# A change to a kernel

A Trainium2 kernel in raw Bass. Each change is traced through the code before it is run; then its result is given, and at the end why.

## The inputs

From the reference program:

~~~python
kernel_name = 'mk_gnn_resnorm_d2_gnn_r8_069c86'
~~~

The reference program's inputs, by name, type and shape:

~~~text
x: float32 [1250, 512]
src: int32 [21250]
dst: int32 [21250]
L0_gnn_W: float32 [512, 512]
L0_gnn_a: float32 [1024, 1]
L0_gnn_base_w: float32 [512, 512]
L0_gnn_spline_w: float32 [512, 512, 8]
L1_gnn_W1: float32 [512, 512]
L1_gnn_b1: float32 [512]
L1_gnn_W2: float32 [512, 512]
L1_gnn_b2: float32 [512]
L1_gnn_gamma: float32 [512]
L1_gnn_beta: float32 [512]
~~~

## The kernel

This version passes the check below. Parts that the changes do not touch are left out, as marked.

~~~python
import concourse.bass as bass
from concourse import mybir
from contextlib import ExitStack
F32 = mybir.dt.float32
R32 = mybir.dt.float32r
F16 = mybir.dt.float16
U16 = mybir.dt.uint16
I32 = mybir.dt.int32
ALU = mybir.AluOpType
ACT = mybir.ActivationFunctionType
AX = mybir.AxisListType
N = 1250
F = 512
P = 125
J = N // P
FT = F // 128
E = 21250
KC = E // P
CPB = KC // J
SLACK = 2
NB = 6
CH = 3
W = 418
NP = CH * W
EROWS = 85
EH = KC // EROWS
NS = 8
GRID_STEP = 2.0 / 5
GRID_0 = -3 * GRID_STEP - 1.0
SLOPE = 0.2
ABSENT = 1e30
EPS = 1e-5
HALF = J // 2
HW = HALF * P
STEPS = FT * (NS + 1)
SILU = -1
STEP_ORDER = [(0, SILU), (1, SILU)] + [(it, c) for it in range(FT) for c in range(-1, NS)
                                       if c != SILU or it > 1]
IOTA = N + 2 * P
def at_least(eng, sem, value):
    if isinstance(value, int) and value <= 0:
        return
    eng.wait_ge(sem, value)
class CountingSemaphores:
    def __init__(self, sem, kind):
        self.onehot_ready = sem(kind + "_onehot_ready")
        self.chunks_summed = sem(kind + "_chunks_summed")
        self.block_taken = sem(kind + "_block_taken")
        self.staged = sem(kind + "_staged")
        self.turned = sem(kind + "_turned")
        self.turn_taken = sem(kind + "_turn_taken")
        self.masked = sem(kind + "_masked")
        self.max_ready = sem(kind + "_max_ready")
def pipeline(steps, *parts):
    for slot in range(-max(lead for lead, _ in parts), steps):
        for lead, part in parts:
            if 0 <= slot + lead < steps:
                part(slot + lead)
def gnn_kernel(nc, x, src, dst, W0, a0, base_w, spline_w, W1, b1, W2, b2, gamma, beta, out):
    ctx = ExitStack()
    with ctx:
        def keep(name, shape, dt):
            return ctx.enter_context(nc.sbuf_tensor(name, shape, dt))
        def region(name, size, *lives):
            made = []
            for life in lives:
                with ExitStack() as stack:
                    made += [stack.enter_context(nc.sbuf_tensor(*t)) for t in life]
            keep(name, [128, size // 4], F32)
            return made
        def sem(name):
            return ctx.enter_context(nc.semaphore(name))
        x_f = keep("x_f", [P, J, F], F32)
        ident = keep("ident", [128, 128], F32)
        ones = keep("ones", [128, 128], F32)
        ones_r = keep("ones_r", [128, 128], R32)
        ec = keep("ec", [P, 2, KC + 4], F32)
# ... lines 78 to 81 left out
        flag = keep("flag", [1, 1], I32)
# ... lines 83 to 135 left out
        (junk, wab, dgn, lob, hib, viol, agg, zt) = region(
            "place_6", 20096,
            [("junk", [128, 2, F], F32), ("wab", [P, 2, F], F32), ("dgn", [P, J, P], F32),
             ("lob", [P, KC + 18], F32), ("hib", [P, KC + 18], F32), ("viol", [P, KC + 2], F32)],
            [("agg", [128, FT, NP], F32)],
            [("zt", [128, FT, NP], F32)])
        def x1_high(j):
            return x1_parts[:, j // HALF, 0, j % HALF, :]
        def x1_low(j):
            return x1_parts[:, j // HALF, 1, j % HALF, :]
        raws = [raw0, raw1, raw2, raw3]
        bases = [base0, base1, base2, base3]
        ps = ctx.enter_context(nc.psum_tensor("ps", [128, 8, 512], F32))
        edges_in = sem("edges_in"); x_in = sem("x_in"); w_in = sem("w_in"); a_in = sem("a_in")
        cols_in = sem("cols_in"); raw_in = [sem(f"raw{i}_in") for i in range(FT)]; w12_in = sem("w12_in")
        consts = sem("consts"); consts_v = sem("consts_v"); edges_f = sem("edges_f"); edges_t = sem("edges_t")
        edges_ready = sem("edges_ready")
# ... lines 153 to 156 left out
        viol_sum = sem("viol_sum"); flag_ready = sem("flag_ready")
# ... lines 158 to 182 left out
        PSW = [(3 * par, 3 * par + 3) for par in range(2)]
        def wide(par):
            return ps[0:P, PSW[par][0]:PSW[par][1], 0:W]
        def rows(t):
            return t.rearrange("p (c w) -> p c w", w=W)
        ROUNDS = ((0, 4), (4, 8), (8, J))
        TURN_AT = ((8, 10), (12, 14))
        def turn_block(pe, sems, b, r0, rounds, apart=1):
            at_least(pe, sems.staged, b + 1)
            for r in rounds:
                lo, hi = ROUNDS[r]
                bank = 6 + (r0 + r) % 2
                at_least(pe, sems.turn_taken, 3 * b + r - apart)
                for n, rt in enumerate(range(lo, hi)):
                    last = pe.transpose(ps[0:P, bank, n * P:(n + 1) * P], stage[:, rt * P:(rt + 1) * P],
                                        ident[0:P, 0:P])
                last.then_inc(sems.turned, 1)
        def take_block(act, sems, b, summed, par):
            at_least(act, sems.chunks_summed, summed)
            at_least(act, sems.turned, 3 * b)
            act.activation(rows(stage[:, :]), wide(par), ACT.Copy).then_inc(sems.staged, 1)
            act.activation(ct[:, bass.ds(b, 1), :].rearrange("p o (c w) -> p (o c) w", w=W), wide(par),
                           ACT.Copy).then_inc(sems.block_taken, 1)
        def take_turned(act, sems, b, r0):
            if isinstance(b, int) and b == 0:
                act.wait_ge(crc_padded, 1)
            for r, (lo, hi) in enumerate(ROUNDS):
                bank = 6 + (r0 + r) % 2
                at_least(act, sems.turned, 3 * b + r + 1)
                bankv = ps[0:P, bank, 0:(hi - lo) * P].rearrange("p (n c) -> p n c", c=P)
                act.activation(crc[:, lo:hi, bass.ds(b * P, P)], bankv, ACT.Copy)
                if r == 0:
                    at_least(act, sems.masked, b)
                act.activation(pen[:, lo:hi, :], bankv, ACT.Relu, bias=absent[0:P, :],
                               scale=-ABSENT).then_inc(sems.turn_taken, 1)
        def mask_block(pool, sems, b):
            at_least(pool, sems.turn_taken, 3 * (b + 1))
            at_least(pool, sems.max_ready, b)
            mask_tiles(pool, b, 0, J).then_inc(sems.masked, 1)
        def mask_tiles(eng, b, lo, hi):
            trow = t_b[:, bass.ds(b * P, P)].rearrange("p (o c) -> p o c", o=1).broadcast_to([P, hi - lo, P])
            return eng.tensor_tensor(tm[:, lo:hi, :], trow, pen[:, lo:hi, :], ALU.subtract)
        def max_block(dve, sems, b):
            at_least(dve, sems.masked, b + 1)
            dve.tensor_reduce(mxb[:, :, bass.ds(b, 1)], tm[:, :, :], AX.X, ALU.max).then_inc(sems.max_ready, 1)
        def chunk_free(b, m):
            if m >= NB:
                return CPB * b + m - NB + 3
            if isinstance(b, int) and b == 0:
                return (0, 0, 0, 0, 1, 2)[m]
            before = (12, 13, 14, 15, 16, 11)[m]
            return CPB * (b - 1) + before + 3
        def each_pair(eng, body):
            body(0, True, False)
            with eng.Fori(1, J // 2 - 1) as i:
                body(i, False, False)
            body(J // 2 - 1, False, True)
        DEN_BANKS = (4, 5, 4)
        ROW_BANKS = ((6, 7, 6), (0, 1, 2))
        LAST_BANKS = (6, 7, 0)
        PASS_BANKS = ((0, 1, 2, 3, 4), (5, 6, 7, 0, 1))
        H_BANKS = (2, 3, 4, 5)
        X1_GROUPS = ((0, HALF), (5, 7), (7, J))
        X1_LOW_DVE, X1_LOW_POOL = (0, 1, 2, 3, 4, 7, 9), (5, 6, 8)
        M_BANKS = (6, 7, 0, 1)
        SPLIT_AT = STEPS + STEP_ORDER.index((FT - 1, SILU)) + 1
        OUT_GROUPS = ((0, 3), (3, 6), (6, 8), (8, J))
        LARGEST_BANKS = (1, 2, 5)
        SHARED = (9, 16)
        FIRST_SLOT = 4
        SUMMED = KC + SLACK
        def shared_count(b, m):
            return len(SHARED) * (b - 2) + SHARED.index(m) + 1
        def widths(c):
            return min(W, N - c * W)
        def chunk(c):
            return slice(c * W, (c + 1) * W)
        def diagonal(dve, diag, col, p, tiles):
            eye = ident[0:p, 0:p].rearrange("p (o c) -> p o c", o=1).broadcast_to([p, tiles, p])
            val = col.rearrange("p (t o) -> p t o", o=1).broadcast_to([p, tiles, p])
            return dve.tensor_tensor(diag, eye, val, ALU.mult)
        def tile_stats(dve, ready, stat, j):
            dve.wait_ge(ready, j + 1)
            dve.bn_stats(stats[:, j, :], x_f[:, j, :]).then_inc(stat, 1)
        def tile_moments(dve, stat, var, g):
            for j in range(*X1_GROUPS[g]):
                dve.wait_ge(stat, j + 1)
                dve.bn_aggr(mv[:, j, :], stats[:, j, :]).then_inc(var, 1)
        def layer_std(act, var, std, g):
            lo, hi = X1_GROUPS[g]
            act.wait_ge(var, hi)
            act.activation(rstd[:, lo:hi], mv[:, lo:hi, 1], ACT.Sqrt, bias=eps[0:P, :]).then_inc(std, 1)
        def invert_std(dve, std, step, g):
            group = slice(*X1_GROUPS[g])
            dve.wait_ge(std, g + 1)
            dve.reciprocal(rstd[:, group], rstd[:, group]).then_inc(step, 1)
        def scale_tile(dve, step, ready, j):
            dve.wait_ge(step, 1 + sum(j >= hi for _, hi in X1_GROUPS))
            dve.tensor_scalar(x_f[:, j, :], x_f[:, j, :], mv[:, j, 0:1], rstd[:, j:j + 1],
                              ALU.subtract, ALU.mult).then_inc(ready, 1)
        def skip_first(part):
            return lambda q: part(q) if q else None
        def spline(q):
            return q // STEPS * FT * NS + sum(c != SILU for _, c in STEP_ORDER[:q % STEPS])
        def weight_of(q):
            it, c = STEP_ORDER[q % STEPS]
            if c == SILU:
                return bases[it][:, :, :]
            return raws[it].rearrange("p t (i c) -> p c t i", c=NS)[:, c, :, :]
        def turned_weight(q):
            if q < STEPS:
                return ps[:, 5 + q % 2, :].rearrange("p (t i) -> p t i", i=128)
            return weight_of(q)
        def tiled(t):
            return t.rearrange("p (t i) -> p t i", i=128)
        def split_x1(eng, j, ready):
            eng.wait_ge(x1_hi, j + 1)
            eng.tensor_tensor(x1_low(j), x_f[:, j, :], x1_high(j).bitcast(F32), ALU.subtract).then_inc(ready, 1)
        def spline_slot(q):
            return sb_[:, q % 4, :] if q % 4 < 3 else sb_3[:, :]
        def is_silu(q):
            return STEP_ORDER[q % STEPS][1] == SILU
        def each_block(eng, body):
            body(0)
            with eng.Fori(1, J - 1) as b:
                body(b)
        block = ctx.enter_context(nc.Block())
        @block.sync
        def _(sp):
# ... lines 312 to 316 left out
            for i, v in enumerate((b1, b2, gamma, beta)):
                sp.dma_start(cols[:, i, :], v.rearrange("(t p) -> p t", p=128),
                             allow_slow_non_contiguous=True
                             ).then_inc(cols_in, 16)
            sw = spline_w.rearrange("(t p) i c -> p t (i c)", p=128)
            bw = base_w.rearrange("(t p) i -> p t i", p=128)
            def load_raw(it):
                sp.dma_start(raws[it][:, :, :], sw[:, :, it * 1024:(it + 1) * 1024]).then_inc(raw_in[it], 16)
                sp.dma_start(bases[it][:, :, :], bw[:, :, it * 128:(it + 1) * 128]).then_inc(raw_in[it], 16)
# ... lines 326 to 335 left out
            for lo, hi in OUT_GROUPS:
                sp.wait_ge(out_ready, min(hi, J - 1))
                if hi == J:
                    sp.wait_ge(last_ready, 1)
# ... lines 340 to 342 left out
        def _(pool):
            pool.memset(ident[:, :], 0.0).then_inc(consts, 1)
            pool.memset(ones[:, :], 1.0).then_inc(consts, 1)
            pool.wait_ge(consts, 2)
            pool.affine_select(out=ident[:, :], in_=ident[:, :], compare_op=ALU.not_equal, fill=1.0, base=0,
# ... lines 348 to 363 left out
            def node_product(i, j, slot):
                at_least(pool, st_ready, (1 - i) * J + j - 1)
                pool.tensor_tensor(junk[0:P, slot:slot + 1, :], x_f[:, bass.ds(j, 1), :],
                                   wab[:, i:i + 1, :], ALU.mult).then_inc(product, 1)
# ... lines 368 to 373 left out
            pool.memset(crc[:, :, N:], 0).then_inc(crc_padded, 1)
            def pair(i, first, last):
                for par in range(2):
                    b = 2 * i + par
                    if not (last and par == 1):
                        node_product(0, b, par)
                    if last and par == 0:
                        node_product(0, J - 1, 1)
                    if first:
                        pool.wait_ge(st_rows, 1)
                    if not (last and par == 1):
                        mask_block(pool, fast, b)
                    pool.wait_ge(x_hi_ready, b + 1)
                    pool.tensor_tensor(xl[:, bass.ds(b, 1), :], x_f[:, bass.ds(b, 1), :],
                                       xh[:, bass.ds(b, 1), :].bitcast(F32), ALU.subtract).then_inc(x_lo_ready, 1)
            each_pair(pool, pair)
            pool.wait_ge(flag_ready, 1)
            general = pool.value_load(flag[0:1, 0:1], min_val=0, max_val=1)
            with pool.If(general != 0):
                each_block(pool, lambda b: mask_block(pool, slow, b))
                pool.nop()
            def low_part(q):
                pool.wait_ge(p_hi, q + 1)
                at_least(pool, p_used, q - 1)
                pool.tensor_tensor(pl[:, q % 2, :], wk[:, q % 5, :], ph[:, q % 2, :].bitcast(F32),
                                   ALU.subtract).then_inc(p_lo, 1)
            def normalise(q):
                c, t = q // J - 1, q % J - 4
                if c >= 0 and 0 <= t < FT:
                    pool.wait_ge(rden_ready, 2 * (c + 1))
                    pool.wait_ge(agg_taken, c * FT + t + 1)
                    pool.tensor_tensor(agg[:, t, chunk(c)], agg[:, t, chunk(c)], rden[:, :], ALU.mult)\
                        .then_inc(agg_ready, 1)
            pipeline(CH * J, (1, low_part), (0, normalise))
            def basis_sum(q):
                if not is_silu(q):
                    pool.wait_ge(cubed, spline(q) + 1)
                    pool.tensor_tensor(spline_slot(q), spline_slot(q), bb[:, spline(q) % 2, :],
                                       ALU.add).then_inc(basis, 1)
            def basis_low(q):
                pool.wait_ge(basis_hi, q + 1)
                at_least(pool, step_used, q - 1)
                pool.tensor_tensor(bl[:, q % 2, :], spline_slot(q), bh[:, q % 2, :].bitcast(F32),
                                   ALU.subtract).then_inc(basis_lo, 1)
            basis_low(0)
            pipeline(2 * STEPS, (1, skip_first(basis_low)), (3, basis_sum))
            def hidden_low(c, t):
                pool.wait_ge(a1_hi, c * FT + t + 1)
                at_least(pool, m2_sum, c)
                pool.tensor_tensor(a1l[:, t, :], a1[:, t, :], a1h[:, t, :].bitcast(F32),
                                   ALU.subtract).then_inc(a1_lo, 1)
# ... lines 425 to 430 left out
        def _(act):
            act.wait_ge(consts, 4)
            act.activation(ones_r[:, :], ones[:, :], ACT.Copy).then_inc(consts_v, 1)
            act.wait_ge(wa_wide, 1)
            act.activation(wab[:, :, :], ps[0:P, 6:8, :], ACT.Copy).then_inc(wab_ready, 1)
            def node_sum(i, j, slot):
                act.wait_ge(product, (1 - i) * J + j + 1)
                act.activation(junk[0:P, slot, :], junk[0:P, slot, :], ACT.Copy,
                               accum_out=st[:, i, bass.ds(j, 1)]).then_inc(st_ready, 1)
            def take_row(i, row):
                for r, (lo, hi) in enumerate(ROUNDS):
                    act.wait_ge(st_wide, 3 * i + r + 1)
                    act.activation(row[:, lo * P:hi * P], ps[0:P, ROW_BANKS[i][r], 0:(hi - lo) * P], ACT.Copy)\
                       .then_inc(row_taken, 1)
                act.nop().then_inc(st_rows, 1)
            def onehot_src(b, m):
                k = CPB * b + m + SLACK
                if m != SHARED[0]:
                    act.wait_ge(onehot_act, shared_count(b, m) - 1)
                act.wait_ge(fast.chunks_summed, chunk_free(b, m))
                act.activation(off[:, :], iota[:, 0:NP], ACT.Abs, bias=ec[:, 0, bass.ds(k, 1)], scale=-1.0)\
                   .then_inc(off_ready, 1)
                act.wait_ge(off_ready, shared_count(b, m))
                act.activation(oh_src[:, m % NB, :], off[:, :], ACT.Relu, bias=ones[0:P, 0:1], scale=-1.0)\
                   .then_inc(onehot_act, 1)
            for j in range(J):
                node_sum(1, j, j % 2)
            def pair(i, first, last):
                for par in range(2):
                    b = 2 * i + par
                    if first and par == 1:
                        take_row(0, t_b)
                    if not first:
                        onehot_src(b, SHARED[0])
                    if not (first and par == 0):
                        take_turned(act, fast, b - 1, 1 - par)
                    if last and par == 1:
                        take_row(1, s_b)
                    if not first:
                        onehot_src(b, SHARED[1])
                    act.wait_ge(x_in, 16)
                    act.activation(xh[:, bass.ds(b, 1), :], x_f[:, bass.ds(b, 1), :], ACT.Copy)\
                       .then_inc(x_hi_ready, 1)
                    if not (last and par == 1):
                        take_block(act, fast, b, CPB * (b + 1) + SLACK, par)
                        node_sum(0, b, par)
                    if last and par == 0:
                        node_sum(0, J - 1, 1)
            each_pair(act, pair)
            act.wait_ge(flag_ready, 1)
            general = act.value_load(flag[0:1, 0:1], min_val=0, max_val=1)
            with act.If(general != 0):
                def general_block(b):
                    take_block(act, slow, b, KC * (b + 1), 0)
                    take_turned(act, slow, b, 0)
                each_block(act, general_block)
                act.wait_ge(slow.chunks_summed, KC * J)
                act.wait_ge(slow.turned, 3 * (J - 1))
                act.wait_ge(slow.masked, J - 1)
# ... lines 490 to 493 left out
            def last_bank(r):
                lo, hi = ROUNDS[r]
                return ps[0:P, LAST_BANKS[r], 0:(hi - lo) * P].rearrange("p (n c) -> p n c", c=P)
            def last_counts(r):
                lo, hi = ROUNDS[r]
                act.activation(crc[:, lo:hi, (J - 1) * P:N], last_bank(r), ACT.Copy).then_inc(counts_ready, 1)
            def take_largest(r):
                lo, hi = ROUNDS[r]
                act.wait_ge(zm_wide, r + 1)
                act.activation(zm_b[:, lo * P:hi * P], ps[0:P, LARGEST_BANKS[r], 0:(hi - lo) * P], ACT.Copy)\
                   .then_inc(zm_row, 1)
# ... lines 505 to 516 left out
            def high_part(q):
                act.wait_ge(p_ready, q + 1)
                at_least(act, p_used, q - 1)
                act.activation(ph[:, q % 2, :], wk[:, q % 5, :], ACT.Copy).then_inc(p_hi, 1)
            def exponential(q):
                act.wait_ge(shifted, q + 1)
                act.activation(wk[:, q % 5, :], wk[:, q % 5, :], ACT.Exp).then_inc(exped, 1)
            def take_sums(c, tiles):
                for t in tiles:
                    act.activation(agg[:, t, chunk(c)], ps[:, t, 0:W], ACT.Copy).then_inc(agg_taken, 1)
            def take_chunk(q):
                if q and q % J == 0:
                    act.wait_ge(p_used, q)
                    take_sums(q // J - 1, range(FT))
            pipeline(CH * J, (0, take_chunk), (1, high_part), (3, exponential))
            def distance(q):
                if not is_silu(q):
                    n = spline(q)
                    act.wait_ge(u_ready, n // NS + 1)
                    at_least(act, clipped, n - 1)
                    act.activation(vb[:, n % 2, :], u_b[:, n // NS % 2, :], ACT.Abs,
                                   bias=knot[:, n % NS:n % NS + 1]).then_inc(dist, 1)
            def square(q):
                at_least(act, basis_lo, q - 3)
                if is_silu(q):
# ... lines 542 to 544 left out
                    act.activation(spline_slot(q), agg[:, it, g * HW:(g + 1) * HW], ACT.Silu)\
                       .then_inc(silu_ready, 1)
                    return
                n = spline(q)
                act.wait_ge(clipped, n + 1)
# ... lines 550 to 552 left out
            def weight_high(q):
                act.wait_ge(w_turned, q + 1) if q < STEPS else act.wait_ge(w_kept, q - STEPS + 1)
                at_least(act, step_used, q - 1)
                act.activation(tiled(wh[:, q % 2, :]), turned_weight(q), ACT.Copy).then_inc(w_hi, 1)
            def basis_high(q):
                if is_silu(q):
                    act.wait_ge(silu_ready, q // STEPS * FT + STEP_ORDER[q % STEPS][0] + 1)
                else:
                    act.wait_ge(basis, spline(q) + 1)
                at_least(act, step_used, q - 1)
                act.activation(bh[:, q % 2, :], spline_slot(q), ACT.Copy).then_inc(basis_hi, 1)
            def x1_high_part(j):
                act.wait_ge(x1_ready, j + 1)
                act.wait_ge(w_lo, SPLIT_AT if j < HALF else Q)
                act.activation(x1_high(j), x_f[:, j, :], ACT.Copy).then_inc(x1_hi, 1)
            Q = 2 * STEPS
# ... lines 569 to 580 left out
            def count_high(q):
                at_least(act, c_used, q - 1)
                act.activation(ch[q % 2][:, :], crc[:, q % J, chunk(q // J)], ACT.Copy).then_inc(c_hi, 1)
            def h_high(c):
                for t in range(FT):
                    act.wait_ge(c_used, (c + 1) * J)
                    at_least(act, m1_sum, c * FT)
                    act.activation(hh[:, t, :], ps[:, H_BANKS[t], 0:W], ACT.Copy).then_inc(h_hi, 1)
            def hidden(c, t):
                act.wait_ge(m1_sum, c * FT + t + 1)
                at_least(act, a1_lo, (c - 1) * FT + t + 1)
                at_least(act, m2_sum, c * FT)
                act.activation(a1[:, t, :], ps[:, M_BANKS[t], 0:W], ACT.Relu, bias=cols[:, 0, t:t + 1]).then_inc(a1_ready, 1)
            def hidden_high(c, t):
                act.wait_ge(a1_ready, c * FT + t + 1)
                act.activation(a1h[:, t, :], a1[:, t, :], ACT.Copy).then_inc(a1_hi, 1)
            def take_z(c):
                for t in range(FT):
                    act.wait_ge(m2_sum, c * FT + t + 1)
                    act.activation(zt[:, t, chunk(c)], ps[:, M_BANKS[t], 0:W], ACT.Identity,
                                   bias=cols[:, 1, t:t + 1]).then_inc(z_ready, 1)
            def wide_counts_high(c):
                with act.If(general != 0):
                    for j in range(J):
                        at_least(act, wide_used, c * J + j)
                        act.activation(ch_wide, crc[:, j, chunk(c)], ACT.Copy).then_inc(wide_hi, 1)
                    act.nop()
            act.wait_ge(cols_in, 64)
            act.wait_ge(diag_added, J)
            def mlp_high(i):
                act.wait_ge(w12_in, 32)
                act.activation((w1h, w2h)[i][:, :, :], w12[:, i, :, :], ACT.Copy).then_inc(mlp_hi, 1)
# ... lines 613 to 657 left out
                                   scale=bsc[:, t, 0:1]).then_inc(z_normed_act, 1)
            for g, (lo, hi) in enumerate(OUT_GROUPS):
                act.wait_ge(out_var, hi)
                act.activation(rstd[:, lo:hi], mv[:, lo:hi, 1], ACT.Sqrt, bias=eps[0:P, :]).then_inc(out_std, 1)
                act.wait_ge(out_rstd, g + 1)
                for j in range(lo, min(hi, J - 1)):
                    act.activation(x_f[:, j, :], x_f[:, j, :], ACT.Identity, bias=mv[:, j, 0:1],
                                   scale=rstd[:, j:j + 1]).then_inc(out_ready, 1)
        @block.vector
        def _(dve):
            dve.wait_ge(edges_in, 32)
            dve.tensor_copy(e_f[:, :, :], e_i[:, :, :]).then_inc(edges_f, 1)
            dve.wait_ge(edges_t, 1)
            dve.wait_ge(consts, 4)
            for i in range(2):
                last = dve.tensor_copy(ec[:, i, 0:KC].rearrange("p (q h) -> p h q", h=EH),
                                       ps[0:P, 7, i * KC:(i + 1) * KC].rearrange("p (h q) -> p h q", h=EH))
            last.then_inc(edges_ready, 1)
            dve.wait_ge(edges_ready, 1)
            dve.tensor_tensor(viol[:, 0:KC], ec[:, 1, 0:KC], lob[:, 0:KC], ALU.is_lt).then_inc(viol_step, 1)
            dve.wait_ge(viol_step, 1)
            dve.tensor_tensor(lob[:, 0:KC], ec[:, 1, 0:KC], hib[:, SLACK:SLACK + KC], ALU.is_ge).then_inc(viol_step, 1)
            dve.wait_ge(viol_step, 2)
            dve.tensor_tensor(viol[:, 0:KC], viol[:, 0:KC], lob[:, 0:KC], ALU.add).then_inc(viol_step, 1)
            dve.wait_ge(viol_step, 3)
            dve.tensor_reduce(viol[:, KC:KC + 1], viol[:, 0:KC], AX.X, ALU.max).then_inc(viol_step, 1)
            def weight_sums():
                dve.wait_ge(w_in, 16)
                dve.wait_ge(a_wide, 1)
                for i in range(2):
                    for k in range(FT):
                        n = i * FT + k
                        at_least(dve, wa_ready, n - 1)
                        dve.tensor_tensor_reduce(out=junk[:, n % 2, :], in0=w_st[:, k, :], in1=ps[:, 3 + i, :],
                                                 scale=1.0, scalar=0.0, op0=ALU.mult, op1=ALU.add,
                                                 accum_out=wa[:, i, k:k + 1]).then_inc(wa_ready, 1)
                dve.wait_ge(wa_ready, 2 * FT)
                for i in range(2):
                    diagonal(dve, dga[:, i, :, :], wa[:, i, :], 128, FT).then_inc(dga_ready, 1)
                dve.wait_ge(viol_sum, 1)
                dve.tensor_scalar(flag[:, :], ps[0:1, 5, 0:1], 1.0, None, ALU.min).then_inc(flag_ready, 1)
            def onehot(sems, k, slot, window, width, shared=False):
                if not shared:
                    dve.tensor_scalar(oh_src[:, slot, :], iota[:, 0:NP], ec[:, 0, bass.ds(k, 1)], None,
                                      ALU.is_equal)
                dve.tensor_scalar(oh_dst[:, slot, 0:width], iota[:, bass.ds(window * P, width)],
                                  ec[:, 1, bass.ds(k, 1)], None, ALU.is_equal).then_inc(sems.onehot_ready, 1)
            for k in range(SLACK):
                onehot(fast, k, FIRST_SLOT + k, 0, P)
            def pair(i, first, last):
                for par in range(2):
                    b = 2 * i + par
                    for m in range(CPB):
                        at_least(dve, fast.chunks_summed, chunk_free(b, m))
                        onehot(fast, CPB * b + m + SLACK, m % NB, b, P if m < CPB - 2 * SLACK else 2 * P,
                               not first and m in SHARED)
                        if first and par == 0 and m == 2:
                            weight_sums()
                        if first and par == 1 and m == 9:
                            dve.wait_ge(st_ready, J)
                            diagonal(dve, dgn[:, :, :], st[:, 1, :], P, J).then_inc(dgn_ready, 1)
                        if last and par == 1 and m == 7:
                            dve.wait_ge(st_ready, 2 * J)
                            dve.wait_ge(st_wide, len(ROUNDS))
                            diagonal(dve, dgn[:, :, :], st[:, 0, :], P, J).then_inc(dgn_ready, 1)
                        if m == 10 and not first:
                            max_block(dve, fast, b - 2)
            each_pair(dve, pair)
            max_block(dve, fast, J - 2)
            general = dve.value_load(flag[0:1, 0:1], min_val=0, max_val=1)
            with dve.If(general != 0):
                dve.wait_ge(fast.chunks_summed, SUMMED)
                def recount(b):
                    at_least(dve, slow.chunks_summed, KC * b)
                    onehot(slow, 0, 0, b, P)
                    with dve.Fori(1, KC) as k:
                        dve.wait_ge(slow.chunks_summed, KC * b + k)
                        onehot(slow, k, 0, b, P)
                def general_block(b):
                    recount(b)
                    max_block(dve, slow, b)
# ... lines 739 to 744 left out
            for r, (lo, hi) in enumerate(ROUNDS):
                dve.wait_ge(pen_ready, r + 1)
                mask_tiles(dve, J - 1, lo, hi).then_inc(mx_step, 1)
                dve.wait_ge(mx_step, 4 * r + 1)
                dve.tensor_reduce(mxb[:, lo:hi, J - 1:J], tm[:, lo:hi, :], AX.X, ALU.max).then_inc(mx_step, 1)
                dve.wait_ge(mx_step, 4 * r + 2)
                dve.tensor_reduce(mx[:, lo:hi], mxb[:, lo:hi, :], AX.X, ALU.max).then_inc(mx_step, 1)
                dve.wait_ge(mx_step, 4 * r + 3)
                dve.tensor_tensor(mx[:, lo:hi], mx[:, lo:hi], st[:, 0, lo:hi], ALU.add).then_inc(mx_step, 1)
                dve.wait_ge(mx_step, 4 * r + 4)
                diagonal(dve, dgn[:, lo:hi, :], mx[:, lo:hi], P, hi - lo).then_inc(zm_step, 1)
            def softmax_maximum(r):
                cols_r = slice(ROUNDS[r][0] * P, NP if r == 2 else ROUNDS[r][1] * P)
                dve.wait_ge(zm_row, r + 1)
                dve.scalar_tensor_tensor(m_b[:, cols_r], zm_b[:, cols_r], SLOPE, zm_b[:, cols_r],
                                         ALU.mult, ALU.max).then_inc(m_row, 1)
            def lower(q):
                at_least(dve, p_lo, q - 4)
                dve.scalar_tensor_tensor(wk[:, q % 5, :], s_b[:, chunk(q // J)], st[:, 1, q % J:q % J + 1],
                                         zm_b[:, chunk(q // J)], ALU.add, ALU.min).then_inc(low, 1)
            def leak(q):
                if q == J:
                    dve.wait_ge(m_row, len(ROUNDS))
                dve.wait_ge(low, q + 1)
                dve.scalar_tensor_tensor(wk[:, q % 5, :], wk[:, q % 5, :], SLOPE, wk[:, q % 5, :],
                                         ALU.mult, ALU.max).then_inc(leaky, 1)
            def shift(q):
                dve.wait_ge(leaky, q + 1)
                dve.tensor_tensor(wk[:, q % 5, :], wk[:, q % 5, :], m_b[:, chunk(q // J)],
                                  ALU.subtract).then_inc(shifted, 1)
            def weigh(q):
                dve.wait_ge(exped, q + 1)
                dve.tensor_tensor(wk[:, q % 5, :], wk[:, q % 5, :], ct[:, q % J, chunk(q // J)],
                                  ALU.mult).then_inc(p_ready, 1)
            def position(n):
                at_least(dve, dist, NS * (n - 1))
                g, it = n // FT, n % FT
                if g:
                    dve.wait_ge(last_agg_ready, FT)
                dve.tensor_scalar(u_b[:, n % 2, :], agg[:, it, g * HW:(g + 1) * HW], 1.0 / GRID_STEP,
                                  -GRID_0 / GRID_STEP, ALU.mult, ALU.add).then_inc(u_ready, 1)
            def denominator(c):
                dve.wait_ge(den_sum, c + 1)
                at_least(dve, agg_ready, c * FT)
                dve.tensor_scalar(rden[:, :], ps[:, DEN_BANKS[c], 0:W], 0.5, None, ALU.max).then_inc(den_read, 1)
            def invert(c, half):
                part = slice(half * W // 2, (half + 1) * W // 2)
                dve.wait_ge(den_read, c + 1)
                dve.reciprocal(rden[:, part], rden[:, part]).then_inc(rden_ready, 1)
            def denominators(q):
                c, j = q // J - 1, q % J
                if c >= 0 and j == 0:
                    denominator(c)
                if c >= 0 and j in (1, 2):
                    invert(c, j - 1)
            softmax_maximum(0)
            dve.wait_ge(m_row, 1)
            pipeline(CH * J, (3, shift), (4, lower), (2, weigh), (4, leak),
                     (4, lambda q: softmax_maximum((5, 7).index(q) + 1) if q in (5, 7) else None),
                     (0, denominators))
            denominator(CH - 1)
# ... lines 806 to 810 left out
            def clip(q):
                if not is_silu(q):
                    n = spline(q)
                    dve.wait_ge(dist, n + 1)
                    at_least(dve, cubed, n - 2)
                    dve.tensor_scalar(ab[:, n % 3, :], vb[:, n % 2, :], 2.0, 0.0, ALU.subtract, ALU.min)
                    dve.tensor_scalar(cb[:, n % 3, :], vb[:, n % 2, :], 1.0, 0.0, ALU.subtract, ALU.min)\
                       .then_inc(clipped, 1)
            def cube(q):
                if not is_silu(q):
                    n = spline(q)
                    dve.wait_ge(squared, n + 1)
                    dve.scalar_tensor_tensor(spline_slot(q), spline_slot(q), -1.0 / 6, ab[:, n % 3, :],
                                             ALU.mult, ALU.mult)
                    dve.scalar_tensor_tensor(bb[:, n % 2, :], bb[:, n % 2, :], 4.0 / 6, cb[:, n % 3, :],
                                             ALU.mult, ALU.mult).then_inc(cubed, 1)
            def weight_low(q):
                dve.wait_ge(w_hi, q + 1)
                dve.tensor_tensor(tiled(wl[:, q % 2, :]), turned_weight(q), tiled(wh[:, q % 2, :]).bitcast(F32),
                                  ALU.subtract).then_inc(w_lo, 1)
            def weight_kept(q):
                if q < STEPS:
                    dve.wait_ge(w_turned, q + 1)
                    dve.tensor_copy(weight_of(q), turned_weight(q)).then_inc(w_kept, 1)
            def add_x(j):
                g, n = j // HALF, j % HALF
                dve.wait_ge(step_used, (g + 1) * STEPS)
                dve.tensor_tensor(x_f[:, j, :], ps[0:P, PASS_BANKS[g][n], :], x_f[:, j, :], ALU.add)\
                   .then_inc(added, 1)
            def next_position(q):
                if not is_silu(q) and spline(q) and spline(q) % NS == 0:
                    position(spline(q) // NS)
            Q = 2 * STEPS
            weight_low(0)
            def first_half(q):
# ... lines 846 to 856 left out
                if 4 <= q < 4 + J:
                    rt = q - 4
                    dve.tensor_tensor(crc[:, rt, rt * P:(rt + 1) * P], crc[:, rt, rt * P:(rt + 1) * P],
                                      ident[0:P, 0:P], ALU.add).then_inc(diag_added, 1)
                if 0 <= q - STEPS - 5 < HALF:
                    tile_stats(dve, added, ln_stat, q - STEPS - 5)
# ... lines 863 to 892 left out
            def mlp_low(i):
                hi, lo = ((w1h, w1l), (w2h, w2l))[i]
                dve.wait_ge(mlp_hi, i + 1)
                dve.tensor_tensor(lo[:, :, :], w12[:, i, :, :], hi[:, :, :].bitcast(F32), ALU.subtract)\
                   .then_inc(mlp_lo, 1)
            mlp_low(0)
            def batch_stats(c):
                for t in range(FT):
                    dve.wait_ge(z_ready, c * FT + t + 1)
                    dve.bn_stats(bstats[:, t, c, :], zt[:, t, c * W:c * W + widths(c)]).then_inc(bn_stat, 1)
            for c in range(CH):
# ... lines 904 to 914 left out
                if c == 0:
                    mlp_low(1)
                else:
                    batch_stats(c - 1)
            batch_stats(CH - 1)
# ... lines 920 to 931 left out
            for h in range(2):
                half = slice(h * HW, (h + 1) * HW)
                for t in range(2, FT):
                    dve.tensor_scalar(zt[:, t, half], zt[:, t, half], bsc[:, t, 0:1], bsc[:, t, 1:2],
                                      ALU.mult, ALU.add).then_inc(z_normed, 1)
            def finish_scale(g):
                lo, hi = OUT_GROUPS[g]
                dve.wait_ge(out_std, g + 1)
                dve.reciprocal(rstd[:, lo:hi], rstd[:, lo:hi]).then_inc(out_inverse, 1)
                dve.wait_ge(out_inverse, g + 1)
                dve.scalar_tensor_tensor(mv[:, lo:hi, 0], mv[:, lo:hi, 0], -1.0, rstd[:, lo:hi],
                                         ALU.mult, ALU.mult).then_inc(out_rstd, 1)
            for g, (lo, hi) in enumerate(OUT_GROUPS):
                for j in range(lo, hi):
                    dve.wait_ge(z_turned, j + 1)
                    dve.scalar_tensor_tensor(x_f[:, j, :], x_f[:, j, :], 2.0, ps[0:P, j % 8, :], ALU.mult,
                                             ALU.add).then_inc(out_added, 1)
                if g:
                    finish_scale(g - 1)
# ... lines 951 to 956 left out
            finish_scale(len(OUT_GROUPS) - 1)
            dve.wait_ge(out_rstd, len(OUT_GROUPS))
            dve.tensor_scalar(x_f[:, J - 1, :], x_f[:, J - 1, :], rstd[:, J - 1:J], mv[:, J - 1, 0:1],
                              ALU.mult, ALU.add).then_inc(last_ready, 1)
        @block.tensor
        def _(pe):
            pe.wait_ge(consts, 4)
            pe.wait_ge(edges_f, 1)
            for i in range(2):
                for h in range(EH):
                    at = (i * EH + h) * EROWS
                    last = pe.transpose(ps[0:P, 7, at:at + EROWS], e_f[:, i, h * P:(h + 1) * P],
                                        ident[0:EROWS, 0:EROWS])
            last.then_inc(edges_t, 1)
            pe.wait_ge(a_in, 16)
            for i in range(2):
                last = pe.matmul(ps[:, 3 + i, :], ones[0:1, :], a_row[0:1, i * F:(i + 1) * F], start=True, stop=True)
            last.then_inc(a_wide, 1)
            pe.wait_ge(viol_step, 4)
            pe.wait_ge(edges_ready, 1)
            pe.matmul(ps[0:1, 5, 0:1], viol[:, KC:KC + 1], ones[0:P, 0:1], start=True, stop=True)\
              .then_inc(viol_sum, 1)
            def spread_weights():
                for i in range(2):
                    pe.wait_ge(dga_ready, i + 1)
                    last = pe.matmul(ps[0:P, 6 + i, :], ones[:, 0:P],
                                     dga[:, i, :, :].rearrange("p t c -> p (t c)"), start=True, stop=True)
                last.then_inc(wa_wide, 1)
            def spread_row(i):
                pe.wait_ge(dgn_ready, i + 1)
                pe.wait_ge(*((fast.block_taken, J - 1) if i else (wab_ready, 1)))
                for r, (lo, hi) in enumerate(ROUNDS):
                    if i == 0:
                        at_least(pe, row_taken, r - 1)
                    pe.matmul(ps[0:P, ROW_BANKS[i][r], 0:(hi - lo) * P], ones[0:P, 0:P],
                              dgn[:, lo:hi, :].rearrange("p j c -> p (j c)"), start=True, stop=True)\
                      .then_inc(st_wide, 1)
            def count(slot, off, par, start, stop):
                for c in range(CH):
                    last = pe.matmul(ps[0:P, 3 * par + c, 0:W], oh_dst[:, slot, off:off + P],
                                     oh_src[:, slot, chunk(c)], start=start, stop=stop)
                return last
            for k in range(SLACK):
                pe.wait_ge(fast.onehot_ready, k + 1)
                count(FIRST_SLOT + k, 0, 0, k == 0, False).then_inc(fast.chunks_summed, 1)
            def pair(i, first, last):
                for par in range(2):
                    b = 2 * i + par
                    for m in range(CPB):
                        pe.wait_ge(fast.onehot_ready, CPB * b + m + SLACK + 1)
                        if not first and m in SHARED:
                            pe.wait_ge(onehot_act, shared_count(b, m))
                        op = count(m % NB, 0, par, False, m == CPB - 1)
                        if m >= CPB - 2 * SLACK and not (last and par == 1):
                            if m == CPB - 2 * SLACK:
                                at_least(pe, fast.block_taken, b)
                                if first and par == 0:
                                    pe.wait_ge(flag_ready, 1)
                            op = count(m % NB, P, 1 - par, m == CPB - 2 * SLACK, False)
                        op.then_inc(fast.chunks_summed, 1)
                        if first and par == 0 and m == 2:
                            spread_weights()
                        if first and par == 1 and m == 10:
                            spread_row(0)
                        if first and par == 1 and m == TURN_AT[1][0]:
                            pe.wait_ge(row_taken, 3)
                        if m in TURN_AT[first] and not (first and par == 0):
                            turn_block(pe, fast, b - 1, 1 - par, ((0, 1), (2,))[TURN_AT[first].index(m)])
                        if last and par == 1 and m == 9:
                            spread_row(1)
            each_pair(pe, pair)
            pe.wait_ge(flag_ready, 1)
            general = pe.value_load(flag[0:1, 0:1], min_val=0, max_val=1)
            with pe.If(general != 0):
                pe.wait_ge(row_taken, 6)
                pe.wait_ge(fast.turn_taken, 3 * (J - 1))
                def recount(b, par):
                    pe.wait_ge(slow.onehot_ready, KC * b + 1)
                    count(0, 0, par, True, False).then_inc(slow.chunks_summed, 1)
                    with pe.Fori(1, KC - 1) as k:
                        pe.wait_ge(slow.onehot_ready, KC * b + k + 1)
                        count(0, 0, par, False, False).then_inc(slow.chunks_summed, 1)
                    pe.wait_ge(slow.onehot_ready, KC * (b + 1))
                    count(0, 0, par, False, True).then_inc(slow.chunks_summed, 1)
                def general_block(b):
                    at_least(pe, slow.block_taken, b)
                    recount(b, 0)
                    turn_block(pe, slow, b, 0, range(len(ROUNDS)), 0)
# ... lines 1045 to 1057 left out
            for r, (lo, hi) in enumerate(ROUNDS):
                pe.wait_ge(zm_step, r + 1)
                if r == 2:
                    pe.wait_ge(last_taken, 1)
                pe.matmul(ps[0:P, LARGEST_BANKS[r], 0:(hi - lo) * P], ones[0:P, 0:P],
                          dgn[:, lo:hi, :].rearrange("p j c -> p (j c)"), start=True, stop=True)\
                  .then_inc(zm_wide, 1)
            pe.wait_ge(x_lo_ready, J)
# ... lines 1066 to 1087 left out
            def turn_weight(q):
                at_least(pe, w_lo, q - 1)
                at_least(pe, w_kept, q - 1)
                pe.wait_ge(raw_in[STEP_ORDER[q][0]], 32)
                for ot in range(FT):
                    last = pe.transpose(ps[:, 5 + q % 2, ot * 128:(ot + 1) * 128], weight_of(q)[:, ot, :],
                                        ident[:, :])
                last.then_inc(w_turned, 1)
            Q = 2 * STEPS
            pe.wait_ge(den_read, CH - 1)
            turn_weight(0)
            for q in range(Q):
# ... lines 1100 to 1104 left out
                for n in range(HALF):
                    if q == 0:
                        pe.wait_ge(*((last_agg_taken, n + 1) if n < 2 else
                                     (agg_taken, (CH - 1) * FT + n - 1) if n < FT else (den_read, CH)))
                    if start and q:
# ... lines 1110 to 1119 left out
            def wide_counts(c):
                with pe.If(general != 0):
                    for j in range(J):
                        pe.wait_ge(wide_lo, c * J + j + 1)
                        for t in range(FT):
                            last = pe.matmul(ps[:, H_BANKS[t], 0:W], x1_high(j)[:, t * 128:(t + 1) * 128], cl,
                                             start=False, stop=False)
                        last.then_inc(wide_used, 1)
                    pe.nop()
# ... lines 1129 to 1147 left out
            def layer(c, w_high, w_low, in_high, in_low, in_ready, taken, summed):
                for o_t in range(FT):
                    taken(o_t)
                    o = ps[:, M_BANKS[o_t], 0:W]
                    for t in range(FT):
                        if o_t == 0:
                            pe.wait_ge(in_ready, c * FT + t + 1)
                        part = slice(o_t * 128, (o_t + 1) * 128)
                        pe.matmul(o, w_high[:, t, part], in_high[:, t, :], start=t == 0, stop=False)
                        pe.matmul(o, w_high[:, t, part], in_low[:, t, :], start=False, stop=False)
                        last = pe.matmul(o, w_low[:, t, part], in_high[:, t, :], start=False, stop=t == FT - 1)
                    last.then_inc(summed, 1)
            def hidden_layer(c):
                layer(c, w1h, w1l, hh, hl, h_lo,
                      lambda t: at_least(pe, z_ready, (c - 1) * FT + t + 1), m1_sum)
            def output_layer(c):
                layer(c, w2h, w2l, a1h, a1l, a1_lo,
                      lambda t: at_least(pe, a1_ready, c * FT + t + 1), m2_sum)
# ... lines 1166 to 1185 left out
_INS = ["x", "src", "dst", "L0_gnn_W", "L0_gnn_a", "L0_gnn_base_w", "L0_gnn_spline_w", "L1_gnn_W1", "L1_gnn_b1",
        "L1_gnn_W2", "L1_gnn_b2", "L1_gnn_gamma", "L1_gnn_beta"]
def kernel(**inputs):
# ... lines 1189 to 1194 left out
    for name in _INS:
        a = _np.ascontiguousarray(inputs[name])
        arrays[f"in_{name}"] = a
        args.append(nc.dram_tensor(f"in_{name}", a.shape, _mybir.dt.from_np(a.dtype), kind="ExternalInput").ap())
    args.append(nc.dram_tensor("out_0", (N, F), _mybir.dt.float32, kind="ExternalOutput").ap())
# ... lines 1200 to 1203 left out
~~~

## The check

Each version is built for the chip and then run in the instruction-level simulator with its race detector on. The run must end, and the outputs must be finite and agree with the reference within bounds. A version can fail by a data race, a semaphore race, a deadlock, NaN or inf, wrong values, a read of memory that it has not written, or a refusal by the build. The simulator fills memory that was never written with NaN and refuses most reads of bytes that still belong to an earlier tile.

## Change 1, to the kernel above

~~~diff
--- before.py
+++ after.py
@@ -251,6 +251,8 @@
         SHARED = (9, 16)
         FIRST_SLOT = 4
         SUMMED = KC + SLACK
+        def shared(m, first_pair, last_block):
+            return not first_pair and m in (SHARED[:1] if last_block else SHARED)
         def shared_count(b, m):
             return len(SHARED) * (b - 2) + SHARED.index(m) + 1
         def widths(c):
@@ -466,7 +468,7 @@
                         take_turned(act, fast, b - 1, 1 - par)
                     if last and par == 1:
                         take_row(1, s_b)
-                    if not first:
+                    if not first and not (last and par == 1):
                         onehot_src(b, SHARED[1])
                     act.wait_ge(x_in, 16)
                     act.activation(xh[:, bass.ds(b, 1), :], x_f[:, bass.ds(b, 1), :], ACT.Copy)\
@@ -673,14 +675,15 @@
                 last = dve.tensor_copy(ec[:, i, 0:KC].rearrange("p (q h) -> p h q", h=EH),
                                        ps[0:P, 7, i * KC:(i + 1) * KC].rearrange("p (h q) -> p h q", h=EH))
             last.then_inc(edges_ready, 1)
-            dve.wait_ge(edges_ready, 1)
-            dve.tensor_tensor(viol[:, 0:KC], ec[:, 1, 0:KC], lob[:, 0:KC], ALU.is_lt).then_inc(viol_step, 1)
-            dve.wait_ge(viol_step, 1)
-            dve.tensor_tensor(lob[:, 0:KC], ec[:, 1, 0:KC], hib[:, SLACK:SLACK + KC], ALU.is_ge).then_inc(viol_step, 1)
-            dve.wait_ge(viol_step, 2)
-            dve.tensor_tensor(viol[:, 0:KC], viol[:, 0:KC], lob[:, 0:KC], ALU.add).then_inc(viol_step, 1)
-            dve.wait_ge(viol_step, 3)
-            dve.tensor_reduce(viol[:, KC:KC + 1], viol[:, 0:KC], AX.X, ALU.max).then_inc(viol_step, 1)
+            def stray_edges():
+                dve.wait_ge(edges_ready, 1)
+                dve.tensor_tensor(viol[:, 0:KC], ec[:, 1, 0:KC], lob[:, 0:KC], ALU.is_lt).then_inc(viol_step, 1)
+                dve.wait_ge(viol_step, 1)
+                dve.tensor_tensor(lob[:, 0:KC], ec[:, 1, 0:KC], hib[:, SLACK:SLACK + KC], ALU.is_ge).then_inc(viol_step, 1)
+                dve.wait_ge(viol_step, 2)
+                dve.tensor_tensor(viol[:, 0:KC], viol[:, 0:KC], lob[:, 0:KC], ALU.add).then_inc(viol_step, 1)
+                dve.wait_ge(viol_step, 3)
+                dve.tensor_reduce(viol[:, KC:KC + 1], viol[:, 0:KC], AX.X, ALU.max).then_inc(viol_step, 1)
             def weight_sums():
                 dve.wait_ge(w_in, 16)
                 dve.wait_ge(a_wide, 1)
@@ -694,14 +697,13 @@
                 dve.wait_ge(wa_ready, 2 * FT)
                 for i in range(2):
                     diagonal(dve, dga[:, i, :, :], wa[:, i, :], 128, FT).then_inc(dga_ready, 1)
-                dve.wait_ge(viol_sum, 1)
-                dve.tensor_scalar(flag[:, :], ps[0:1, 5, 0:1], 1.0, None, ALU.min).then_inc(flag_ready, 1)
             def onehot(sems, k, slot, window, width, shared=False):
                 if not shared:
                     dve.tensor_scalar(oh_src[:, slot, :], iota[:, 0:NP], ec[:, 0, bass.ds(k, 1)], None,
                                       ALU.is_equal)
                 dve.tensor_scalar(oh_dst[:, slot, 0:width], iota[:, bass.ds(window * P, width)],
                                   ec[:, 1, bass.ds(k, 1)], None, ALU.is_equal).then_inc(sems.onehot_ready, 1)
+            dve.wait_ge(edges_ready, 1)
             for k in range(SLACK):
                 onehot(fast, k, FIRST_SLOT + k, 0, P)
             def pair(i, first, last):
@@ -710,9 +712,13 @@
                     for m in range(CPB):
                         at_least(dve, fast.chunks_summed, chunk_free(b, m))
                         onehot(fast, CPB * b + m + SLACK, m % NB, b, P if m < CPB - 2 * SLACK else 2 * P,
-                               not first and m in SHARED)
+                               shared(m, first, last and par == 1))
                         if first and par == 0 and m == 2:
+                            stray_edges()
                             weight_sums()
+                        if first and par == 0 and m == 6:
+                            dve.wait_ge(viol_sum, 1)
+                            dve.tensor_scalar(flag[:, :], ps[0:1, 5, 0:1], 1.0, None, ALU.min).then_inc(flag_ready, 1)
                         if first and par == 1 and m == 9:
                             dve.wait_ge(st_ready, J)
                             diagonal(dve, dgn[:, :, :], st[:, 1, :], P, J).then_inc(dgn_ready, 1)
@@ -972,11 +978,11 @@
             for i in range(2):
                 last = pe.matmul(ps[:, 3 + i, :], ones[0:1, :], a_row[0:1, i * F:(i + 1) * F], start=True, stop=True)
             last.then_inc(a_wide, 1)
-            pe.wait_ge(viol_step, 4)
             pe.wait_ge(edges_ready, 1)
-            pe.matmul(ps[0:1, 5, 0:1], viol[:, KC:KC + 1], ones[0:P, 0:1], start=True, stop=True)\
-              .then_inc(viol_sum, 1)
             def spread_weights():
+                pe.wait_ge(viol_step, 4)
+                pe.matmul(ps[0:1, 5, 0:1], viol[:, KC:KC + 1], ones[0:P, 0:1], start=True, stop=True)\
+                  .then_inc(viol_sum, 1)
                 for i in range(2):
                     pe.wait_ge(dga_ready, i + 1)
                     last = pe.matmul(ps[0:P, 6 + i, :], ones[:, 0:P],
@@ -1004,7 +1010,7 @@
                     b = 2 * i + par
                     for m in range(CPB):
                         pe.wait_ge(fast.onehot_ready, CPB * b + m + SLACK + 1)
-                        if not first and m in SHARED:
+                        if shared(m, first, last and par == 1):
                             pe.wait_ge(onehot_act, shared_count(b, m))
                         op = count(m % NB, 0, par, False, m == CPB - 1)
                         if m >= CPB - 2 * SLACK and not (last and par == 1):
~~~

### Trace

1. Hunks in order.
 - A helper `shared(m, first_pair, last_block)` is added. It touches no memory.
 - ACT: `onehot_src(b, SHARED[1])` is skipped when `last and par == 1`. This touches `off`, `oh_src` slot 4, `off_ready`, `onehot_act`, and a wait on `fast.chunks_summed`.
 - DVE: the `viol` chain becomes `stray_edges()`, touching `viol`, `lob`, `hib` and `viol_step`.
 - DVE: the flag write leaves `weight_sums` (bank 5, `flag`, `flag_ready`), and `dve.wait_ge(edges_ready, 1)` moves before the SLACK one-hots.
 - DVE pair: the `shared(...)` argument; `stray_edges()` at m 2; the flag at m 6 of block 0.
 - PE: the wait on `viol_step` and the `viol` matmul into bank 5 move into `spread_weights`.
 - PE pair: the `onehot_act` wait is governed by `shared(...)`.

2. Names and constants. E = 21250 and P = 125 give KC = 170, CPB = 17, J = 10, NB = 6. `each_pair` gives i = 0 (first), a loop over i = 1..3, then i = 4 (last). In DVE `onehot` the parameter `shared` shadows the helper only inside that function, where `if not shared` wants a boolean. The call in `pair` resolves to the outer helper and fills the sixth positional argument. Its values are False for blocks 0 and 1; True at m 9 and 16 for blocks 2 to 8; True at m 9 only for block 9.

3. Do ACT, DVE and PE agree on who makes each one-hot? ACT skips only (9, 16). DVE then writes `oh_src` at (9, 16), and PE omits its wait there. ACT's final count is `shared_count(9, 9)` = 2*7+0+1 = 15, and the largest printed wait is PE's 15 at (9, 9). For (8, 16) the count is 14, and ACT still makes it. No printed wait asks for 16.

4. Is DVE's new write into `oh_src[:, 4, :]` safe? The previous occupant of slot 4 is m 10 of block 9. DVE waits for `chunk_free(9, 16)` = 153+16-6+3 = 166. PE's counter after (9, 10) is 2+153+11 = 166, so PE has finished with the slot. ACT's old write there, at (8, 16), was awaited by PE through `onehot_act` 14 before PE's count, and DVE's later `chunks_summed` waits order after that count.

5. The new DVE read is `ec[:, 0, 171]`, since k = 153+16+2 = 171 and `ec` has 174 columns. ACT used the same column before, and DVE already reads its neighbour 170 at m 15 as well as 171 of row 1. The filler of the pad columns is in left-out lines. The operands are the form DVE uses for every non-shared chunk.

6. Does PE see that `oh_src` before counting? It waits for `onehot_ready` >= 17*9+16+2+1 = 172. The increment sits on the `oh_dst` instruction, issued second. The Trainium skill's VectorE page describes a strict FIFO queue whose next op does not start until the pipe empties, so completion of the second op follows completion of the first. PE's dependence is on the later op's completion semaphore, not on issue. Totals: 2 + 170 = 172 increments, exactly reached.

7. What else went with the removed waits? On ACT, the wait for 166 came before the `xh` write of block 9. That write needs only `x_in` and overlaps no printed counting buffer; block 0 wrote the same tensor without such a wait. Pool takes it through `x_hi_ready` 10 as before.

8. On PE, waiting for `onehot_act` 16 also implied that ACT had finished `take_row(1, s_b)` (banks 0, 1, 2) and `take_turned` of block 8 (banks 6, 7, 6). Does anything printed still order PE's later use of those banks? After PE's (9, 9), `spread_row(1)` writes banks 0-2 once; blocks 9's counts use banks 3-5 only, since the spill into `1 - par` is excluded by `not (last and par == 1)`. The general branch waits explicitly: `pe.wait_ge(row_taken, 6)` and `pe.wait_ge(fast.turn_taken, 3 * (J - 1))`.

9. On the ordinary path, LAST_BANKS (6, 7, 0) are the next targets, in PE lines 1045 to 1057, which are left out, with ACT's 490 to 493. A transpose of block 9 needs that block staged after all 172 chunks. If ACT stages it, its queue order puts the staging after `take_row`. Who stages it is not printed, so this place stays open but with no fault shown. Banks 1, 2 and 5 are written later, behind `zm_step`, itself behind `pen_ready`.

10. Now the moved `viol` chain. Its inputs: `ec` is ordered by `edges_ready`, waited before the SLACK one-hots, so those reads of `ec` keep their guard. `lob` and `hib` lie in the first life of `place_6`, beside `junk`, `wab`, `dgn` and `viol`, with disjoint bytes. One-hots for k 0, 1 and m 0..2 write other tensors. The chain keeps waits 1, 2, 3 on `viol_step`; `agg` and `zt` reuse the bytes far later.

11. Can block 0 deadlock? DVE makes one-hots up to m 2 (`onehot_ready` = 5; `chunk_free` zero), then runs `stray_edges` (`viol_step` 4), then `weight_sums`, which needs `a_wide` from PE's early matmuls. PE counts five chunks, then in `spread_weights` waits for `viol_step` 4, increments `viol_sum`, and waits for `dga_ready` 1, 2. DVE goes on to m 4, 5, 6 with needs 1, 2, 3; PE stands at 5. DVE then waits for `viol_sum` 1, already issued ahead of the `dga_ready` waits. PE asks for `flag_ready` at m 13, needing DVE past m 6 only. No cycle.

12. PSUM banks during this. The `viol` matmul writes bank 5 while DVE may read banks 3 and 4 in `tensor_tensor_reduce`; these are different banks. The Trainium skill makes two engines in one bank and quadrant an error, so the later count into banks 3, 4, 5 matters: at m 13 it stands behind `pe.wait_ge(flag_ready, 1)`. The flag instruction follows DVE's own `wa_ready` wait for 8, so reads of 3 and 4 are finished, and the flag's completion covers the read of 5. That count uses `start=True`, so accumulation begins clean. Bank 7's edge transposes were read before `edges_ready`, which PE still awaits before writing bank 7.

13. Flag readers: ACT, Pool and PE wait for `flag_ready`. DVE loads `flag` much later with no direct wait; PE's `flag_ready` wait precedes its m 13 sums, and DVE's later `chunks_summed` waits carry that completion back. Covered.

14. Weighing. The riskiest new access is DVE's write of `oh_src` slot 4 at (9, 16), closed by `at_least(dve, fast.chunks_summed, chunk_free(b, m))` and PE's `onehot_ready` wait of 172. The remaining doubt is step 9: the lost side effect of `onehot_act` 16 on banks 0, 6 and 7, where a data race would be the failure. The printed lines show no fault, so a pass is the forecast.

Verdict before the run: it passes the check (chance of passing: 86 in 100).

### Result

The version passed the check.

## Why change 1 passed

A near version failed with a data race:

~~~text
RaceCondition: Single-core race (core 0)
READ(ec) without proper synchronization with prior op WRITE(ec) which is DVE instruction #2, but this READ is only synchronized with DVE instructions through #1.
Prior Instruction I-2636 : DVE TensorCopy wait:S[consts]>=4 out=[dt.float32@ec_set:[[348, 125], [1, 2], [2, 85]]] in=[dt.float32@ps_set+3584:[[4096, 125], [1, 170]]] 
[cut]
~~~

From that version to this one:

~~~diff
--- before.py
+++ after.py
@@ -704,4 +704,5 @@
                 dve.tensor_scalar(oh_dst[:, slot, 0:width], iota[:, bass.ds(window * P, width)],
                                   ec[:, 1, bass.ds(k, 1)], None, ALU.is_equal).then_inc(sems.onehot_ready, 1)
+            dve.wait_ge(edges_ready, 1)
             for k in range(SLACK):
                 onehot(fast, k, FIRST_SLOT + k, 0, P)
~~~

The easiest place to break was the move of the `viol` chain. In the kernel before the change, `dve.wait_ge(edges_ready, 1)` stood ahead of that chain and so also guarded the SLACK one-hots, which read `ec[:, 0, bass.ds(k, 1)]` and `ec[:, 1, bass.ds(k, 1)]`. `stray_edges()` now runs only at m 2 of block 0, and its own wait comes too late for five earlier one-hots (k 0 and 1, m 0 to 2). The passing version repeats the wait before `for k in range(SLACK):`.

The near version lacks only that line. Its message names WRITE(ec) by DVE instruction #2, a TensorCopy from `ps_set+3584`: bank 7 (7*512), the copy of row 0. Program order did not count; DVE was synchronized only through #1, likely the `e_f` copy, reached through `edges_t`. The reading instruction is cut from the message, and is likely the first one-hot.

The rule is on the skill's VectorE page and the message agrees: on VectorE a same-engine read after a write, with no explicit drain between them, needs a semaphore, because the DRAIN after each op is no data-visibility fence. That page measured one intervening op also removing the stale read, so harm on a chip from the near version is not run and unclear.

The trace in hindsight. The forecast was right. Step 10 decided it: `ec` is ordered by `edges_ready`, waited before the SLACK one-hots. The near version shows that this was the fragile spot, though step 14 ranked the `oh_src` slot 4 write higher.

Step 6 is false in "whose next op does not start until the pipe empties": the VectorE page adds that an op which is not held starts earlier, and calls the DRAIN no data-visibility fence. The same step also credits that page with the strict FIFO queue, which the PSUM and TensorE pages state and the VectorE page does not. The recounted figures 166, 172, 171, 15 and 14 hold.

Step 9 rested on left-out lines; the pass settles banks 0, 6 and 7 for the simulator only. Step 5 left the filler of the pad columns unseen, and step 7 spoke only of printed buffers.

To carry over. When a block that begins with a semaphore wait is moved later, list the same-engine instructions that then run before that wait and check whether each still has a wait on the data it reads; on VectorE program order is not enough.
